# A change to a kernel

A Trainium2 kernel in raw Bass. Each change is traced through the code before it is run; then its result is given, and at the end why.

## The inputs

The reference program's inputs, by name, type and shape:

~~~text
L0_attn_x: float32 [2, 1024, 128]
L0_attn_Wq: float32 [128, 128]
L0_attn_Wk: float32 [128, 128]
L0_attn_Wv: float32 [128, 128]
L0_attn_Wo: float32 [128, 128]
L0_attn_Wd: float32 [1, 128]
L0_attn_bd: float32 [1]
L0_attn_out_scale: float32 [1]
L0_ffn_routers: float32 [4, 128, 16]
L0_ffn_W1: float32 [16, 128, 512]
L0_ffn_W2: float32 [16, 512, 128]
L1_attn_W_ctrl: float32 [128, 864]
L1_attn_b_ctrl: float32 [864]
L1_attn_W_block: float32 [64, 2, 2]
L1_attn_qconv_w: float32 [128, 4]
L1_attn_kconv_w: float32 [128, 4]
L1_attn_vconv_w: float32 [128, 4]
L1_attn_rms_m_w: float32 [8]
L1_attn_rms_v_w: float32 [128]
L1_attn_W_out: float32 [256, 128]
L1_attn_b_out: float32 [128]
L1_ffn_router_w: float32 [8, 128]
L1_ffn_router_b: float32 [8]
L1_ffn_expert_w: float32 [8, 128, 128]
L1_ffn_expert_b: float32 [8, 128]
~~~

## The kernel

This version passes the check below. Parts that the changes do not touch are left out, as marked.

~~~python
import math
import concourse.bass as bass
from concourse import mybir
from contextlib import ExitStack
F32 = mybir.dt.float32
BF16 = mybir.dt.bfloat16
I32 = mybir.dt.int32
ALU = mybir.AluOpType
ACT = mybir.ActivationFunctionType
AX_X = mybir.AxisListType.X
def build(nc, ins, out):
    x_in = ins["L0_attn_x"]
    B, S, D = x_in.shape
    P = 128
    N = B * S
    NT = N // P
    TB = S // P
    routers, W1, W2 = ins["L0_ffn_routers"], ins["L0_ffn_W1"], ins["L0_ffn_W2"]
    L, _, E = routers.shape
    FF = W1.shape[2]
    FC = FF // P
    NS = NT + E - 1
    SCALE = float(D) ** -0.5
    G = 4
    NG = NT // G
    R = 4
    PRE = R + (NS - R) % R
    XW = D + 2
    E1 = ins["L1_ffn_expert_w"].shape[0]
    HD = ins["L1_attn_rms_m_w"].shape[0]
    H = D // HD
    K = ins["L1_attn_qconv_w"].shape[1]
    NCTRL = ins["L1_attn_W_ctrl"].shape[1]
    sizes = [D, D // 2, D, D, D, D, H, H, D]
    OFF = [sum(sizes[:n]) for n in range(len(sizes) + 1)]
    HS = 2
    HP = H // HS
    DP = D // HS
    CH = P // HS
    C = N // CH
    NC = S // C
    CB = 512 // C
    SB = 512 // DP
    XN = 2 * HD * HP * HD
    QR = 4
    JP = P // DP
    CG = 4
    CS, SR = 2, 4
    NCS = NC // CS
    VL = 16
    VC = S // VL
    VP = VC // 2
    ORDER = (0, 2, 1, 3)
    LAG = 3
    VQ = VP // 2
    VFINAL = 2
    VADD = VFINAL + 9
    VSUM, VINV = VADD + 1, VADD + 4
    VPROJ = VINV + 1
    READS_AT = NC // 2 + LAG + 1
    LEN_AT, TURN_AT, PROJ_AT = READS_AT + 2, READS_AT + 5, READS_AT + 7
    ROUTE_AT = 1
    HALVES_AT = {4: (0, 1), 6: (2, 3), 7: (4, 5), 8: (6, 7), 15: (14, 15), 20: (20, 21),
                 **{t: (t - 1,) for t in range(9, 15)}, **{t: (t,) for t in range(16, 20)}, **{t: (t + 1,) for t in range(21, C - 1)}}
    EXPERTS_AT = {6: 1, 7: 2, 8: 3, 9: 4, 10: 5, 12: 6, 14: 7, 15: 8, 17: 9, 19: 10, **{2 * t - 2: t for t in range(11, NT)}}
    SUMS_AT = {5: 0, 7: 1, 8: 2, 9: 3, 11: 4, 13: 5, 15: 6, 16: 7, 18: 8, 20: 9, **{2 * t + 1: t for t in range(10, NT - 2)},
               2 * NT - 2: NT - 2, 2 * NT - 1: NT - 1}
    SELT_AT = 4
    BK_AT = 2
    VSTEPS = C - 12
    VPER = 3
    U_EV = 5 * NG + 3 * 2
    V_EV = U_EV + NG
    C_EV = V_EV + 2 * 2
    assert B * NC * HS == P and B * (D // 2) == P and OFF[-1] == NCTRL
    assert VPROJ + 2 * NG < NC and PROJ_AT + 1 < NC
    assert D == P and (NS - PRE) % R == 0 and PRE > R
    xs_dram = [nc.dram_tensor(f"sorted_x{l}", [NS * P, XW], F32, kind="Internal") for l in range(L)]
    y_dram = nc.dram_tensor("results", [N + NS * P, D], F32, kind="Internal")
    with ExitStack() as ctx:
        def sb(name, shape, dt=F32):
            return ctx.enter_context(nc.sbuf_tensor(name, shape, dt))
        def sem(name):
            return ctx.enter_context(nc.semaphore(name))
        PS = ctx.enter_context(nc.psum_tensor("PS", [P, 8, 512], F32))
        W1s = sb("W1s", [P, E * FF])
        W2s = sb("W2s", [P, E * FC * D])
        xres = sb("xres", [P, NT, D])
        xrow = sb("xrow", [P, NT, XW])
        xcur = xrow[:, :, 0:D]
        xT = sb("xT", [P, N])
        slotbuf = sb("slotbuf", [P, 4 * S])
        blank = slotbuf[:, 0:NS * XW].rearrange("p (t d) -> p t d", d=XW)
        qT = sb("qT", [P, N])
        kT = sb("kT", [P, N])
        vtok = sb("vtok", [P, NT, D])
        wdec = sb("wdec", [P, 2, S])
        swt = sb("swt", [P, 2, S])
        retT = sb("retT", [P, S])
        ident = sb("ident", [P, P])
# ... lines 101 to 104 left out
        after = sb("after", [P, P])
# ... lines 106 to 191 left out
        U = 2 * S
# ... lines 193 to 201 left out
        zneg = hbuf[:, :].rearrange("p (r t) -> p r t", r=2)
        Mt = mpl.rearrange("p r i (t c) -> p r i t c", t=VL)
        Zt = zneg.rearrange("p r (t c) -> p r t c", t=VL)
        Kc = qT[:, :].rearrange("p (t h i) -> p t h i", t=C, h=HP)
        Qc = kT[:, :].rearrange("p (t h i) -> p t h i", t=C, h=HP)
# ... lines 207 to 209 left out
        X = [v.rearrange("p (c h i) -> p c h i", h=HP, i=HD) for v in (xcur_f, u[0][:, 0:XN])]
# ... lines 211 to 216 left out
        PT = qT[:, 0:HD * CH].rearrange("p (i c) -> p i c", i=HD)
        QT = qT[:, HD * CH:2 * HD * CH].rearrange("p (j c) -> p j c", j=HD)
        QT0 = u[2][:, 0:HD * CH].rearrange("p (q m c) -> p q m c", q=HS, c=CH)
        Sall = kT[:, 0:HD * CH].rearrange("p (c j) -> p c j", j=HD)
        BD = u[3][:, U // 2:U // 2 + 2 * B * CG * DP].rearrange("p (n b c m) -> p n b c m", n=2, b=B, c=CG)
        BDS = u[3][:, 0:SR * B * CS * DP].rearrange("p (n b c m) -> p n b c m", n=SR, b=B, c=CS)
        gate = u[5].rearrange("p (t d) -> p t d", d=D)
        vproj = u[6].rearrange("p (t d) -> p t d", d=D)
        vT = u[7].rearrange("p (b t) -> p b t", b=B)
        vsq = slotbuf[:, 0:U].rearrange("p (r t) -> p r t", r=2)
        vstd, vinv = mx[:, :].rearrange("p (b t) -> p b t", b=B), first
# ... lines 228 to 235 left out
        def part_rows(q):
            return slice(q * DP, (q + 1) * DP)
        ld_x = [sem(f"ld_x{g}") for g in range(NG)]
        ld_small = sem("ld_small")
# ... lines 240 to 338 left out
        vec_done = sem("vec_done")
        v_ready = sem("v_ready")
        vsq_ready = sem("vsq_ready")
        vms_mm = sem("vms_mm")
# ... lines 343 to 363 left out
        TWO_PI = 2 * math.pi
        TWO_PI_HI = 6.28125
        TWO_PI_LO = TWO_PI - TWO_PI_HI
        PI_DOWN = 3.1415925
        ROUND = 1.5 * 2 ** 23
        y_tiles = y_dram[0:N, :].rearrange("(t p) d -> p t d", p=P)
        xs_tiles = [xs[:, :].rearrange("(t p) d -> p t d", p=P) for xs in xs_dram]
        USES = [(NS - r + R - 1) // R for r in range(R)]
        def passed(l, i, c):
            return i + (c // R + 1 + l * USES[c % R])
        x_tiles = x_in.rearrange("b (t p) d -> p (b t) d", p=P)
        @block.sync
        def _(sp):
# ... lines 377 to 392 left out
            def load(dst, src, **how):
                sp.dma_start(dst, src, **how).then_inc(ld_l1, 16)
# ... lines 395 to 403 left out
            for b in range(B):
                half = slice(b * D // 2, (b + 1) * D // 2)
                for n, part in ((0, OFF[0]), (2, OFF[2])):
                    load(pbias[half, n:n + 2], b_ctrl[part:part + D].rearrange("(p r) -> p r", r=2))
# ... lines 408 to 411 left out
            for q in range(HS):
                for j in range(HD):
                    rows = q * DP + j * HP
                    load(wo_m[rows:rows + HP, :], ins["L1_attn_W_out"][q * DP:(q + 1) * DP, :].rearrange("(h j) o -> j h o", h=HP)[j])
                for n in range(2):
                    a = OFF[6 + n] + q * HP
# ... lines 418 to 421 left out
            for l in range(L):
                def load_tile(i, c):
                    k = i * R + c
                    r = c % R
                    if c >= R:
                        sp.wait_ge(x_tr, k + (l * NS - R + 1))
                        sp.wait_ge(id_ready, k * 2 + 2 * (l * NS - R + 1))
                    src = xs_tiles[l][:, bass.ds(k, 1), :].rearrange("p t d -> p (t d)") if not isinstance(k, int) \
                        else xs_tiles[l][:, k, :]
                    sp.dma_start(xring[:, r, :], src).then_inc(ld_tile[r], 16)
# ... lines 432 to 439 left out
                for g in range(NG):
                    tt = slice(g * G, (g + 1) * G)
                    sp.dma_start(xcur[:, tt, :], y_tiles[:, tt, :]).then_inc(ld_tok[g], 16)
            sp.wait_ge(pads, 1)
# ... lines 444 to 451 left out
        def _(pool):
            seq = [0]
            def step(ins_):
                seq[0] += 1
                ins_.then_inc(pool_seq, 1)
                pool.wait_ge(pool_seq, seq[0])
# ... lines 458 to 513 left out
                def put(i, c):
                    k = i * R + c
                    r = c % R
                    ids, results = (k * 2 + 2 * (l * NS + 1), k + (l * NS + 1))
                    if not isinstance(k, int):
                        ids, results = pool.to_reg(ids), pool.to_reg(results)
                    pool.wait_ge(xs_cleared[l], 16)
                    pool.wait_ge(id_ready, ids)
                    pool.wait_ge(y_ev, results)
                    pool.indirect_dma_start(y_dram[:, :], bass.IndirectOffsetOnAxis(ap=slot_id[:, r:r + 1], axis=0),
                                            yring[:, r, :], None).then_inc(y_put[r], 16)
# ... lines 525 to 537 left out
            def vec_join(m, z, m0, z0, m_out, z_out, n, op):
                for r in range(2):
                    seq[0] += 1
                    pool.tensor_tensor(vprod[:, r, :, :, 0:n], m[:, r, :, :].unsqueeze(2).to_broadcast([P, 2, 2, n]),
                                       m0, ALU.mult).then_inc(pool_seq, 1)
                step(pool.tensor_tensor(yprod[:, :, :, 0:n], m, z0.unsqueeze(1).to_broadcast([P, 2, 2, n]), ALU.mult))
                seq[0] += 1
                pool.tensor_tensor(m_out, vprod[:, :, 0, :, 0:n], vprod[:, :, 1, :, 0:n], ALU.add).then_inc(pool_seq, 1)
                step(pool.tensor_tensor(ysum[:, :, 0:n], yprod[:, :, 0, 0:n], yprod[:, :, 1, 0:n], ALU.add))
                return pool.tensor_tensor(z_out, ysum[:, :, 0:n], z, op)
            def vec_step(t):
                step(vec_join(Mt[:, :, :, t, :], Zt[:, :, t, :], Mt[:, :, :, t - 1, :], Zt[:, :, t - 1, :],
                              Mt[:, :, :, t, :], Zt[:, :, t, :], VC, ALU.subtract))
            def vec_start(k):
                a, c = 4 * k, 4 * k + 4
                step(pool.tensor_tensor(yprod[:, :, :, 0], mquad[:, :, :, k], y0[:, :, a].unsqueeze(1).to_broadcast([P, 2, 2]),
                                        ALU.mult))
                step(pool.tensor_tensor(ysum[:, :, 0], yprod[:, :, 0, 0], yprod[:, :, 1, 0], ALU.add))
                step(pool.tensor_tensor(y0[:, :, c], ysum[:, :, 0], zquad[:, :, k], ALU.add))
            def vec_fill(stride):
                if stride == 4:
                    n, m, z = VQ, mpair[:, :, :, 0::2], zpair[:, :, 0::2]
                else:
                    n, m, z = VP, Mt[:, :, :, VL - 1, 0::2], Zt[:, :, VL - 1, 0::2]
                step(pool.tensor_tensor(yprod[:, :, :, 0:n], m, y0[:, :, 0::stride].unsqueeze(1).to_broadcast([P, 2, 2, n]), ALU.mult))
                step(pool.tensor_tensor(ysum[:, :, 0:n], yprod[:, :, 0, 0:n], yprod[:, :, 1, 0:n], ALU.add))
                return pool.tensor_tensor(y0[:, :, stride // 2::stride], ysum[:, :, 0:n], z, ALU.add)
            def squared_lengths(n):
                pool.wait_ge(sq_ready, NG * (n + 1))
                sq = squares_of[n].rearrange("p (m i) -> p m i", i=HD)
                step(pool.tensor_tensor(sq[:, :, 0:4], sq[:, :, 0:4], sq[:, :, 4:8], ALU.add))
                step(pool.tensor_tensor(sq[:, :, 0:2], sq[:, :, 0:2], sq[:, :, 2:4], ALU.add))
                pool.tensor_tensor(nstd[:, n, :], sq[:, :, 0], sq[:, :, 1], ALU.add).then_inc(len2_ready, 1)
# ... lines 571 to 587 left out
            for t in range(C):
# ... lines 589 to 593 left out
                if t < 4:
# ... lines 595 to 600 left out
                    if t == 3:
                        step(pool.tensor_scalar(Zt[:, :, 0, :], Zt[:, :, 0, :], -1.0, None, ALU.mult))
                elif t < 4 + VSTEPS:
                    for v in range(1 + (t - 4) * (VL - 1) // VSTEPS, 1 + (t - 3) * (VL - 1) // VSTEPS):
                        vec_step(v)
                elif t == 4 + VSTEPS:
                    m, z = Mt[:, :, :, VL - 1, :], Zt[:, :, VL - 1, :]
                    step(vec_join(m[:, :, :, 1::2], z[:, :, 1::2], m[:, :, :, 0::2], z[:, :, 0::2], mpair, zpair, VP, ALU.add))
                elif t == 5 + VSTEPS:
                    step(vec_join(mpair[:, :, :, 1::2], zpair[:, :, 1::2], mpair[:, :, :, 0::2], zpair[:, :, 0::2], mquad, zquad, VQ,
                                  ALU.add))
                    step(pool.memset(y0[:, :, 0], 0.0))
                elif t > 5 + VSTEPS:
                    for k in range(VPER * (t - 6 - VSTEPS), min(VPER * (t - 5 - VSTEPS), VQ - 1)):
                        vec_start(k)
# ... lines 616 to 620 left out
            def result_base(n):
                tt = slice(ORDER[n] * G, (ORDER[n] + 1) * G)
                pool.wait_ge(vp_ev, n + 1)
                pool.wait_ge(ysum_ev, NG)
                pool.wait_ge(gate_ev, NG)
                step(pool.tensor_tensor(vproj[:, tt, :], vproj[:, tt, :], obias[:, :].unsqueeze(1).to_broadcast([P, G, D]), ALU.add))
                step(pool.tensor_tensor(vproj[:, tt, :], vproj[:, tt, :], gate[:, tt, :], ALU.mult))
                pool.tensor_tensor(xres[:, tt, :], xres[:, tt, :], vproj[:, tt, :], ALU.add).then_inc(xg_ready, 1)
# ... lines 629 to 641 left out
        def _(dve):
            seq = [0]
            def step(ins_):
                seq[0] += 1
                ins_.then_inc(dve_seq, 1)
                dve.wait_ge(dve_seq, seq[0])
            def mark(ins_):
                seq[0] += 1
                ins_.then_inc(dve_seq, 1)
                return seq[0]
            def norm_mean(n, g):
                tt = slice(g * G, (g + 1) * G)
                if n == 0:
                    dve.wait_ge(ld_x[g], 16)
                else:
                    dve.wait_ge(ld_tok[g], 16 * L)
                    dve.wait_ge(attn_added, B * (TB // G))
                    step(dve.tensor_tensor(xres[:, tt, :], xres[:, tt, :], xcur[:, tt, :], ALU.add))
                step(dve.tensor_reduce(stat[:, 0, tt], xres[:, tt, :], AX_X, ALU.add))
                step(dve.tensor_scalar(stat[:, 0, tt], stat[:, 0, tt], 1.0 / D, None, ALU.mult))
                dve.tensor_tensor(xcur[:, tt, :], xres[:, tt, :], stat[:, 0, tt].unsqueeze(2).to_broadcast([P, G, D]),
                                  ALU.subtract).then_inc(centred, 1)
            def norm_var(n, g):
                tt = slice(g * G, (g + 1) * G)
                dve.wait_ge(squared, n * NG + g + 1)
                step(dve.tensor_reduce(stat[:, 1, tt], xT[:, g * 512:(g + 1) * 512].rearrange("p (t d) -> p t d", t=G),
                                       AX_X, ALU.add))
                dve.tensor_scalar(stat[:, 1, tt], stat[:, 1, tt], 1.0 / D, 1e-5, ALU.mult, ALU.add).then_inc(ln_var, 1)
            def norm_scale(n, g):
                tt = slice(g * G, (g + 1) * G)
                dve.wait_ge(ln_std, n * NG + g + 1)
                step(dve.reciprocal(stat[:, 1, tt], stat[:, 2, tt]))
                dve.tensor_tensor(xcur[:, tt, :], xcur[:, tt, :], stat[:, 1, tt].unsqueeze(2).to_broadcast([P, G, D]),
                                  ALU.mult).then_inc(layer_x, 1)
            def layernorm(n):
                for g in range(NG + 2):
                    if g < NG:
                        norm_mean(n, g)
                    if 1 <= g <= NG:
                        norm_var(n, g - 1)
                    if g >= 2:
                        norm_scale(n, g - 2)
                dve.wait_ge(layer_x, (n + 1) * NG)
# ... lines 685 to 724 left out
            def attention(b):
# ... lines 726 to 743 left out
                for g in range(TB // G):
                    dve.wait_ge(proj_mm, b * (TB // G) + g + 1)
                    tt = slice(b * TB + g * G, b * TB + (g + 1) * G)
                    dve.scalar_tensor_tensor(out=xres[:, tt, :], in0=PS[:, 6 + g, :].rearrange("p (t d) -> p t d", t=G),
                                             scalar=oscale[:, 0:1], in1=xres[:, tt, :],
# ... lines 749 to 783 left out
            for l in range(L):
# ... lines 785 to 791 left out
                if l < B:
                    attention(l)
                elif l == B:
                    prepare()
                if l == 0:
# ... lines 797 to 806 left out
            def bank():
                dve.wait_ge(pd_mm, job[0] + 1)
                job[0] += 1
                return PS[:, 6 + (job[0] - 1) % 2, :]
            def conv(n):
                o = post[n].rearrange("p (b t) -> p b t", b=B)
                if n:
                    dve.wait_ge(tap_ready, n)
                    parts = [slice(0, B)]
                else:
                    dve.wait_ge(pads, 1)
                    parts = [slice(b, b + 1) for b in range(B)]
                for b in parts:
                    if n == 0:
# ... lines 821 to 831 left out
            def unit(n, dst):
                dve.wait_ge(len_ready, n + 1)
                step(dve.reciprocal(nstd[:, n, :], nstd[:, n, :]))
                v = dst.rearrange("p t h i -> p (t h) i")
                dve.tensor_tensor(v, v, nstd[:, n, :].unsqueeze(2).to_broadcast([P, C * HP, HD]), ALU.mult).then_inc(unit_ready, 1)
                dve.wait_ge(unit_ready, n + 1)
# ... lines 838 to 861 left out
            SUM_AT = [(C // NT * G) * (g + 1) + 4 for g in range(NG - 1)]
            def expert_sum(g):
                tt = slice(g * G, (g + 1) * G)
                dve.wait_ge(ysum_mm, (g + 1) * G)
                dve.tensor_tensor(xres[:, tt, :], xres[:, tt, :], PS[:, 6 + g % 2, :].rearrange("p (t d) -> p t d", t=G),
                                  ALU.add).then_inc(ysum_ev, 1)
            def route2():
                dve.tensor_tensor(lg1[:, 0, :, :], bank()[:, 0:NT * E1].rearrange("p (t e) -> p t e", t=NT),
                              rb1[:, :].unsqueeze(1).to_broadcast([P, NT, E1]), ALU.add).then_inc(pd_ev, 1)
                dve.wait_ge(pd_ev, job[0])
                step(dve.tensor_reduce(mx[:, :], lg1[:, 0, :, :], AX_X, ALU.max))
                dve.tensor_tensor(lg1[:, 1, :, :], lg1[:, 0, :, :], mx[:, :].unsqueeze(2).to_broadcast([P, NT, E1]),
                                  ALU.subtract).then_inc(sh1, 1)
                dve.wait_ge(sh1, 1)
# ... lines 876 to 888 left out
            T_, R_ = slice(0, HD), slice(HD, 2 * HD)
            for t in range(C):
                x, xn = X[t % 2], X[(t + 1) % 2]
                v = Vc[:, t, :, :].rearrange("p h j -> p j h")
                key = Kc[:, t, :, :].unsqueeze(1).to_broadcast([P, HD, HP, HD])
                bkey = bKc[:, t, :, :].unsqueeze(1).to_broadcast([P, HD, HP, HD])
                if t == 0:
                    pred_t = mark(dve.tensor_copy(pred[:, T_, :], Kc[:, 0, :, :].rearrange("p h i -> p i h")))
                    pred_r = mark(dve.tensor_scalar(pred[:, R_, :], v, -1.0, None, ALU.mult))
                    dve.wait_ge(dve_seq, pred_t)
                    outer_t = mark(dve.tensor_tensor(tmp[:, T_, :, :], pred[:, T_, :].unsqueeze(3).to_broadcast([P, HD, HP, HD]),
                                                     bkey, ALU.mult))
                else:
                    dve.wait_ge(x_new, 2 * t)
                    prod_r = mark(dve.tensor_tensor(tmp[:, R_, :, :], x[:, R_, :, :], key, ALU.mult))
                    dve.wait_ge(dve_seq, prod_t)
                    pred_t = mark(dve.tensor_reduce(pred[:, T_, :], tmp[:, T_, :, :], AX_X, ALU.add))
                    dve.wait_ge(dve_seq, prod_r)
                    sum_r = mark(dve.tensor_reduce(pred[:, R_, :], tmp[:, R_, :, :], AX_X, ALU.add))
                    dve.wait_ge(dve_seq, pred_t)
                    outer_t = mark(dve.tensor_tensor(tmp[:, T_, :, :], pred[:, T_, :].unsqueeze(3).to_broadcast([P, HD, HP, HD]),
                                                     bkey, ALU.mult))
                    dve.wait_ge(dve_seq, sum_r)
                    pred_r = mark(dve.tensor_tensor(pred[:, R_, :], pred[:, R_, :], v, ALU.subtract))
                if t == ROUTE_AT:
                    route2()
                elif t == ROUTE_AT + 2:
                    choose2()
                elif t in SUM_AT:
                    expert_sum(SUM_AT.index(t))
                dve.wait_ge(dve_seq, outer_t)
                dve.wait_ge(ax_ready, t + 1)
                if t >= 2:
                    dve.wait_ge(r_ready, t - 1)
                dve.tensor_tensor(xn[:, T_, :, :], aX[:, T_, :, :], tmp[:, T_, :, :], ALU.subtract).then_inc(x_new, 1)
                dve.wait_ge(dve_seq, pred_r)
                outer_r = mark(dve.tensor_tensor(tmp[:, R_, :, :], pred[:, R_, :].unsqueeze(3).to_broadcast([P, HD, HP, HD]),
                                                 bkey, ALU.mult))
                if t < C - 1:
                    dve.wait_ge(x_new, 2 * t + 1)
                    prod_t = mark(dve.tensor_tensor(tmp[:, T_, :, :], xn[:, T_, :, :],
                                                    Kc[:, t + 1, :, :].unsqueeze(1).to_broadcast([P, HD, HP, HD]), ALU.mult))
                dve.wait_ge(dve_seq, outer_r)
                dve.tensor_tensor(xn[:, R_, :, :], aX[:, R_, :, :], tmp[:, R_, :, :], ALU.subtract).then_inc(x_new, 1)
            def vec_final(n):
                r, i = n // 4, n // 2 % 2
                if n == 0:
                    dve.wait_ge(vec_done, 1)
                t4 = sinp.rearrange("p (t c) -> p t c", t=VL)
                if n % 2 == 0:
                    step(dve.tensor_tensor(t4, Mt[:, r, i, :, :], y0[:, i, :].unsqueeze(1).to_broadcast([P, VL, VC]), ALU.mult))
                elif i == 0:
                    step(dve.tensor_tensor(Zt[:, r, :, :], Zt[:, r, :, :], t4, ALU.add))
                else:
                    for b in range(B):
                        rows = slice(b * P // B, (b + 1) * P // B)
                        dve.tensor_tensor(vT[r * P // 2:(r + 1) * P // 2, b, :].rearrange("p (c t) -> p t c", t=VL),
                                          Zt[rows, r, :, :], t4[rows, :, :], ALU.add).then_inc(v_ready, 1)
                    dve.wait_ge(v_ready, B * (r + 1))
            dve.wait_ge(trans_mm, 1)
            dve.tensor_copy(QT0.rearrange("p q m c -> p m q c"),
                            PS[:, 6, :].rearrange("p (m q c) -> p m q c", q=HS, c=CH)).then_inc(qt0_ready, 1)
            dve.wait_ge(trans_ev, 4)
            for b in range(B):
                dve.tensor_tensor(BD[:, 0, b, :, :].rearrange("p c (i h) -> p c i h", h=HP),
                                  PT[:, :, b * NC:b * NC + CG].rearrange("p i c -> p c i").unsqueeze(3).to_broadcast([P, CG, HD, HP]),
                                  headin[:, :].unsqueeze(1).unsqueeze(1).to_broadcast([P, CG, HD, HP]),
                                  ALU.mult).then_inc(bd_first, 1)
            dve.wait_ge(trans_ev, 5)
            dve.wait_ge(s0_ready, 1)
            for b in range(B):
                dve.tensor_copy(Sall[:, b * NC + 1, :], QT[:, :, b * NC]).then_inc(s_ready[b], 1)
            def reads(n):
                half = ORDER[n]
                dve.wait_ge(corr_mm, B * (NC // 2 if half % 2 == 0 else NC))
                src = PS[:, half, :].rearrange("p (c t) -> p c t", t=C)
                cc = slice(half * (CH // NG), (half + 1) * (CH // NG))
                dve.tensor_tensor(oT[:, half * 512:(half + 1) * 512].rearrange("p (c t) -> p c t", t=C), src,
                                  olocT[:, :, cc].rearrange("p t c -> p c t"), ALU.add).then_inc(o_ready, 1)
            def lengths(n):
                half = ORDER[n]
                dve.wait_ge(ostd_ready, n + 1)
                dve.reciprocal(oinv[:, half * G * H:(half + 1) * G * H],
                               ostd[:, half * G * H:(half + 1) * G * H]).then_inc(oinv_ready, 1)
            def normed(n):
                half = ORDER[n]
                dve.wait_ge(o_ready, n + 1)
                dve.wait_ge(oinv_tr, n + 1)
                cols = slice(half * 512, (half + 1) * 512)
                dve.scalar_tensor_tensor(out=mT[:, cols], in0=oT[:, cols], scalar=wmcol[:, 0:1], in1=PS[:, half, :],
                                         op0=ALU.mult, op1=ALU.mult).then_inc(m_ready, 1)
            def result(n):
                half = ORDER[n]
                tt = slice(half * G, (half + 1) * G)
                dve.wait_ge(out_mm, n + 1)
                dve.wait_ge(xg_ready, n + 1)
                step(dve.tensor_tensor(xcur[:, tt, :], PS[:, half, :].rearrange("p (t d) -> p t d", t=G), gate[:, tt, :], ALU.mult))
                dve.tensor_tensor(xres[:, tt, :], xres[:, tt, :], xcur[:, tt, :], ALU.add).then_inc(x3_ready, 1)
            for c in range(1, NC - 1):
                for b in range(B):
                    dve.wait_ge(scan_mm[b], c)
                    dve.tensor_tensor(Sall[:, b * NC + c + 1, :], PS[:, 4 + b, 0:HD], QT[:, :, b * NC + c],
                                      ALU.add).then_inc(s_ready[b], 1)
                if c == 1:
                    expert_sum(NG - 1)
                elif VFINAL <= c < VFINAL + 8:
                    vec_final(c - VFINAL)
                elif c == VADD:
                    dve.wait_ge(vsq_ready, 2 * B)
                    dve.tensor_tensor(vsq[:, 0, :], vsq[:, 0, :], vsq[:, 1, :], ALU.add).then_inc(vadd_ready, 1)
                elif c == VINV:
                    dve.wait_ge(vstd_ready, 1)
                    dve.reciprocal(vinv[:, :], mx[:, :]).then_inc(vinv_ready, 1)
                for n in range(2):
                    if c == READS_AT + n:
                        reads(n)
                    elif c == LEN_AT + n:
                        lengths(n)
                    elif c == TURN_AT + n:
                        normed(n)
            g = NCS - 1
            dve.wait_ge(corr_mm, B * CS * (g - SR + 1))
            for b in range(B):
                dve.wait_ge(s_ready[b], NC - 1)
                c0 = b * NC + g * CS
                dve.tensor_tensor(BDS[:, g % SR, b, :, :].rearrange("p c (j h) -> p (c j) h", h=HP),
                                  Sall[:, c0:c0 + CS, :].rearrange("p c j -> p (c j)").unsqueeze(2).to_broadcast([P, CS * HD, HP]),
                                  headin[:, :].unsqueeze(1).to_broadcast([P, CS * HD, HP]),
                                  ALU.mult).then_inc(bds_last, 1)
            reads(2)
            reads(3)
            result(0)
            result(1)
            lengths(2)
            lengths(3)
            normed(2)
            normed(3)
            result(2)
            result(3)
        @block.scalar
        def _(act):
            def norm_squares(n, g):
                act.wait_ge(centred, n * NG + g + 1)
                act.activation(xT[:, g * 512:(g + 1) * 512].rearrange("p (t d) -> p t d", t=G),
                               xcur[:, g * G:(g + 1) * G, :], ACT.Square).then_inc(squared, 1)
            def norm_roots(n, g):
                tt = slice(g * G, (g + 1) * G)
                act.wait_ge(ln_var, n * NG + g + 1)
                act.activation(stat[:, 2, tt], stat[:, 1, tt], ACT.Sqrt).then_inc(ln_std, 1)
            def tokens_T(l, g):
                act.wait_ge(xt_tr, l * NG + g + 1)
                act.activation(xT[:, g * 512:(g + 1) * 512], PS[:, g % 2, :], ACT.Copy).then_inc(xt_ready, 1)
# ... lines 1041 to 1045 left out
            def qkv():
                for n in range(3 * NG):
                    act.wait_ge(qkv_mm, n + 1)
                    bank = PS[:, 5 + n % 3, :]
                    if n < 2 * NG:
                        dst = (qT, kT)[n // NG][:, (n % NG) * 512:(n % NG + 1) * 512]
                    else:
                        g = n - 2 * NG
                        dst = vtok[:, g * G:(g + 1) * G, :].rearrange("p t d -> p (t d)")
                    act.activation(dst, bank, ACT.Copy).then_inc(qkv_ready, 1)
# ... lines 1056 to 1106 left out
            def bank():
                act.wait_ge(pa_mm, job[0] + 1)
                job[0] += 1
                return PS[:, 2 + (job[0] - 1) % 4, :]
            def plane(n, dst, func):
                by_chunk = dst.rearrange("p (t c) -> p c t", t=VL)
                for h in range(S // 512):
                    act.activation(by_chunk[:, h * 512 // VL:(h + 1) * 512 // VL, :], bank().rearrange("p (c t) -> p c t", t=VL),
                                   func, bias=pbias[:, n:n + 1]).then_inc(pa_ev, 1)
            def ctrl(n, g):
                b, a = g // (S // 512), K - 1 + g % (S // 512) * 512
                act.activation(pre[:, n, b, a:a + 512], bank(), ACT.Identity, bias=cbias[:, n:n + 1]).then_inc(pa_ev, 1)
            def first_tap(n):
                act.wait_ge(pads, 1)
                act.activation(post[n].rearrange("p (b t) -> p b t", b=B), pre[:, n, :, 0:S], ACT.Copy,
                               scale=taps[:, n, 0:1]).then_inc(tap_ready, 1)
            def silu(n):
                act.wait_ge(conv_done, n + 1)
                act.activation(post[n], post[n], ACT.Silu).then_inc(post_ready, 1)
            def chunked(n, dst):
                for g in range(NG):
                    o = bank()
                    act.activation(squares_of[n][:, g * 512:(g + 1) * 512], o, ACT.Square).then_inc(sq_ready, 1)
                    act.activation(dst[:, g * SB:(g + 1) * SB, :, :].rearrange("p t h i -> p (t h i)"), o, ACT.Copy).then_inc(pa_ev, 1)
            def lengths(n):
                act.wait_ge(len2_ready, n + 1)
                act.activation(nstd[:, n, :], nstd[:, n, :], ACT.Sqrt, bias=eps_kq[:, 0:1]).then_inc(len_ready, 1)
# ... lines 1134 to 1167 left out
            def decayed(t):
                for h in range(HP):
                    o = act.activation(aX[:, :, h, :], X[t % 2][:, :, h, :],
                                       ACT.Copy, scale=ab[:, t, h:h + 1])
                o.then_inc(ax_ready, 1)
# ... lines 1173 to 1177 left out
            def reads_evac(g):
                if g == 0:
                    act.wait_ge(planes_ready, 1)
                act.wait_ge(rT_mm, G * (g + 1))
                tt = slice(g * G, (g + 1) * G)
                bank = PS[:, g % 4, :].rearrange("p (t q c) -> p q t c", t=G, q=HS)
                for n, dst in enumerate((qeffT, olocT)):
                    for q in range(HS):
                        o = act.activation(dst[part_rows(q), tt, :], bank[part_rows(n), q, :, :], ACT.Copy)
                o.then_inc(rT_ev, 1)
            def expert_scale(n):
                t = n // 2
                if t >= 2:
                    act.wait_ge(ysum_mm, t - 1)
                act.wait_ge(y1_mm, t + 1)
                act.wait_ge(sel_ready, 1)
                for e in range(n % 2 * (E1 // 2), (n % 2 + 1) * (E1 // 2)):
                    o = act.activation(scaled[:, t % 2, e, :], PS[:, 4 + e // 4, e % 4 * D:(e % 4 + 1) * D], ACT.Copy,
                                       scale=sel[:, t, e:e + 1])
                if n % 2:
                    o.then_inc(y1_ev, 1)
            for t in range(C):
                if t:
                    act.wait_ge(x_new, 2 * t)
                    decayed(t)
                if t % G == 2 and t > G:
                    reads_evac(t // G - 1)
                if 2 <= t < 2 + NG:
# ... lines 1206 to 1226 left out
            PTb = PT.rearrange("p i (b c) -> p b c i", b=B)
            def vec_proj(half):
                act.wait_ge(vp_mm, half + 1)
                act.wait_ge(vinv_ready, 1)
                g = ORDER[half]
                for t in range(g * G, (g + 1) * G):
                    o = act.activation(vproj[:, t, :], PS[:, 6 + half % 2, t % G * D:(t % G + 1) * D],
                                       ACT.Copy, scale=vinv[:, t:t + 1])
                o.then_inc(vp_ev, 1)
            def squares(n):
                half = ORDER[n]
                act.wait_ge(o_ready, n + 1)
                act.activation(osq[:, half * 512:(half + 1) * 512], oT[:, half * 512:(half + 1) * 512],
                               ACT.Square).then_inc(osq_ready, 1)
            def roots(n):
                half = ORDER[n]
                act.wait_ge(oms_mm, n + 1)
                act.activation(ostd[:, half * G * H:(half + 1) * G * H], PS[:, half, 0:G * H], ACT.Sqrt,
                               bias=eps_col[:, 0:1]).then_inc(ostd_ready, 1)
            def spread(n):
                half = ORDER[n]
                act.wait_ge(oinv_ready, n + 1)
                act.activation(oinvx[:, half * 512:(half + 1) * 512].rearrange("p (n j h) -> p n j h", j=HD, h=HP),
                               oinv[:, half * G * H:(half + 1) * G * H].rearrange("p (n h) -> p n h", h=HP)
                               .unsqueeze(2).to_broadcast([P, G * HS, HD, HP]), ACT.Copy).then_inc(oinvx_ready, 1)
            def blocks(g):
                if g >= 2:
                    for b in range(B):
                        act.wait_ge(scan_mm[b], CG * (g - 1) - 1)
                for h in range(HP):
                    o = act.activation(BD[:, g % 2, :, :, h::HP], PTb[:, :, g * CG:(g + 1) * CG, :],
                                       ACT.Copy, scale=headin[:, h:h + 1])
                o.then_inc(bd_ready, 1)
            def vec_square(r):
                for b in range(B):
                    act.wait_ge(v_ready, B * r + b + 1)
                    act.activation(vsq[b * P // B:(b + 1) * P // B, r, :], vT[r * P // 2:(r + 1) * P // 2, b, :],
                                   ACT.Square).then_inc(vsq_ready, 1)
            blocks(1)
            reads_evac(C // G - 1)
            blocks(2)
            vec_square(0)
            blocks(3)
            vec_square(1)
            blocks(4)
            act.wait_ge(vms_mm, 1)
            act.activation(vstd[:, :], PS[:, 6, 0:NT].rearrange("p (t b) -> p b t", b=B), ACT.Sqrt,
                           bias=eps_col[:, 0:1]).then_inc(vstd_ready, 1)
            blocks(5)
            vec_proj(0)
            vec_proj(1)
            blocks(6)
            squares(0)
            vec_proj(2)
            squares(1)
            roots(0)
            spread(0)
            roots(1)
            vec_proj(3)
            spread(1)
            blocks(7)
            for n in range(2, NG):
                squares(n)
            for n in range(2, NG):
                roots(n)
                spread(n)
        @block.tensor
        def _(pe):
            def tokens_T(l, g):
                if l % L == 0:
                    pe.wait_ge(layer_x, l // L * NG + g + 1)
                else:
                    pe.wait_ge(ld_tok[g], 16 * l)
                if g >= 2:
                    pe.wait_ge(xt_ready, l * NG + g - 1)
                for t in range(G):
                    m = pe.transpose(PS[:, g % 2, t * P:(t + 1) * P], xcur[:, g * G + t, :], ident[:, :])
                m.then_inc(xt_tr, 1)
            def logits(l):
                ne = E + 1 if l == 0 else E
                rhs = rw0[:, :] if l == 0 else rw[:, l, :]
                for t in range(NT):
                    if t % G == 0:
                        pe.wait_ge(xt_ready, l * NG + t // G + 1)
                    m = pe.matmul(PS[:, 2, t * ne:(t + 1) * ne], xT[:, t * P:(t + 1) * P], rhs, start=True, stop=True)
                m.then_inc(logits_mm, 1)
            def ranks(l):
                pe.wait_ge(hot_ready, l + 1)
                pe.matmul(PS[:, 3, 0:NT * E], ltri[:, :], hot[:, :, :].rearrange("p t e -> p (t e)"),
                          start=True, stop=False)
                for t in range(NT - 1):
                    later = PS[:, 3, (t + 1) * E:NT * E].rearrange("p (t e) -> p t e", e=E)
                    pe.matmul(later, ones_bf[:, :], hot[:, t:t + 1, :].to_broadcast([P, NT - 1 - t, E]),
                              start=False, stop=(t == NT - 2))
                for t in range(NT):
                    m = pe.matmul(PS[:, 4, 0:E], ones_bf[:, :], hot[:, t, :], start=(t == 0), stop=(t == NT - 1))
                m.then_inc(rank_mm, 1)
            def qkv():
                pe.wait_ge(w_ready, 1)
                for n in range(3 * NG):
                    if n >= 3:
                        pe.wait_ge(qkv_ready, n - 2)
                    bank = PS[:, 5 + n % 3, :]
# ... lines 1330 to 1340 left out
                def scores(j):
                    n = b * TB + TB - 1 - j
                    if n >= 2:
                        pe.wait_ge(sw_ready, n - 1)
                    w = (j + 1) * P
                    s0 = (b * TB + j) * P
                    for h in range(0, w, 512):
                        e = min(w, h + 512)
                        m = pe.matmul(PS[:, 2 * (n % 2) + h // 512, 0:e - h], kT[:, s0:s0 + P],
                                      qT[:, b * S + h:b * S + e], start=True, stop=True)
                    m.then_inc(score_mm, 1)
                def retrieve(j):
                    n = b * TB + TB - 1 - j
                    pe.wait_ge(sw_ready, n + 1)
                    w = (j + 1) * P
                    for h in range(0, w, 512):
                        e = min(w, h + 512)
                        m = pe.matmul(PS[:, 4 + h // 512, 0:e - h], vtok[:, b * TB + j, :], swt[:, n % 2, h:e],
                                      start=(j == TB - 1), stop=(j == h // P))
                    m.then_inc(ret_mm, 1)
# ... lines 1361 to 1373 left out
            def prepare():
                pe.wait_ge(ld_l1, LD_L1)
                pe.wait_ge(pos_ready, B + 1)
                for n in range(2):
                    for e in range(4):
                        m = pe.transpose(PS[:, 6 + n, e * D:(e + 1) * D], ew_raw[:, n * 4 + e, :], ident[:, :])
                    m.then_inc(pd_mm, 1)
                pe.wait_ge(diag_ready, HS)
                pe.wait_ge(pd_ev, 1)
                pe.matmul(PS[:, 6, 0:1], wmrow16[0:1, :, :, :].rearrange("p q i h -> p (q i h)"), ident[0:1, 0:1],
                          start=True, stop=True).then_inc(pd_mm, 1)
                pe.wait_ge(pd_ev, 3)
# ... lines 1386 to 1410 left out
            for l in range(L):
# ... lines 1412 to 1422 left out
                if l < B:
                    attention(l)
                    pe.wait_ge(attn_added, (l + 1) * (TB // G))
                elif l == B:
                    prepare()
                for k in range(PRE):
# ... lines 1429 to 1436 left out
            def abank():
                n = aj[0]
                aj[0] += 1
                if n >= 4:
                    pe.wait_ge(pa_ev, n - 3)
                return PS[:, 2 + n % 4, :]
            def dbank():
                n = dj[0]
                dj[0] += 1
                pe.wait_ge(pd_ev, n - 1)
                return PS[:, 6 + n % 2, :]
            def plane(first_col, stride):
                for h in range(S // 512):
                    o = abank()
                    for b in range(B):
                        m = pe.matmul(o[b * 64:(b + 1) * 64, :], wc[:, first_col:first_col + 63 * stride + 1:stride],
                                      xT[:, b * S + h * 512:b * S + (h + 1) * 512], start=True, stop=True)
                    m.then_inc(pa_mm, 1)
            def ctrl(part, g):
                pe.matmul(abank(), wc[:, OFF[part]:OFF[part + 1]], xT[:, g * 512:(g + 1) * 512],
                          start=True, stop=True).then_inc(pa_mm, 1)
            def by_step(v, t):
                return v.rearrange("p (c t) -> p t c", t=C)[:, t, :]
            def chunks(n):
                pe.wait_ge(post_ready, n + 1)
                for g in range(NG):
                    o = abank()
                    for t in range(SB):
                        v = by_step(post[n], g * SB + t)
                        pe.transpose(o[part_rows(0), t * DP:(t + 1) * DP], v[part_rows(0), :], ident[part_rows(0), part_rows(0)])
                        for q in range(1, HS):
                            m = pe.matmul(o[part_rows(q), t * DP:(t + 1) * DP], v[part_rows(q), :],
                                          ident[part_rows(q), part_rows(q)], start=True, stop=True)
                    m.then_inc(pa_mm, 1)
# ... lines 1471 to 1500 left out
            def experts(t):
                if t:
                    pe.wait_ge(y1_ev, t)
                for n in range(E1 * D // 512):
                    m = pe.matmul(PS[:, 4 + n, :], xT[:, t * P:(t + 1) * P], ewT[:, n * 512:(n + 1) * 512],
                                  start=True, stop=True)
                m.then_inc(y1_mm, 1)
            def expert_sum(t):
                pe.wait_ge(y1_ev, t + 1)
                g, n = t // G, t % G
                if t == 0:
                    pe.wait_ge(selT_ev, 1)
                    pe.wait_ge(ld_ebias, 16 * G)
                if n == 0 and g >= 2:
                    pe.wait_ge(ysum_ev, g - 1)
                if n == 0 and g == 1:
                    pe.wait_ge(gate_ev, NG)
                o = PS[:, 6 + g % 2, n * D:(n + 1) * D]
                for e in range(E1):
                    pe.matmul(o, ident[:, :], scaled[:, t % 2, e, :], start=(e == 0), stop=False)
                pe.matmul(o, selT[:, g * P:(g + 1) * P], ebias[:, n, :], start=False, stop=True).then_inc(ysum_mm, 1)
            def transitions():
# ... lines 1523 to 1536 left out
                for q in range(HS):
                    for j in range(JP):
                        cols = slice(j * 512 // JP, (j + 1) * 512 // JP)
                        o = pe.matmul(PS[part_rows(q), 0, cols], perm[:, j * DP:(j + 1) * DP],
                                      QT0[:, q, :, :].rearrange("p m c -> p (m c)"), start=True, stop=True)
                o.then_inc(trans_mm, 1)
            def reads(t, part=range(HD)):
                g = t // G
                if t % G == 0 and g >= 4:
                    pe.wait_ge(rT_ev, g - 3)
                pe.wait_ge(r_ready, t + 1)
                for i in part:
                    m = pe.matmul(PS[:, g % 4, (t % G) * P:(t % G + 1) * P],
                                  qX[t % QR].rearrange("p c h i -> p (c h) i")[:, :, i], ident[:, :],
                                  start=(i == 0), stop=(i == HD - 1))
                if part.stop == HD:
                    m.then_inc(rT_mm, 1)
# ... lines 1554 to 1579 left out
            def correct(b, c):
                g = c // CS
                if c == 0 and b == 0:
                    pe.wait_ge(rT_ev, C // G)
                if c % CS == 0:
# ... lines 1585 to 1593 left out
            def vec_squares(tiles):
                pe.wait_ge(vadd_ready, 1)
                pe.wait_ge(ysum_ev, NG)
                for t in tiles:
                    m = pe.matmul(PS[:, 6, t * B:(t + 1) * B], vsq[:, 0, t * P:(t + 1) * P], seqmean[:, :], start=True, stop=True)
                if t == TB - 1:
                    m.then_inc(vms_mm, 1)
            def vec_proj(n, tiles):
                if n == 0:
                    pe.wait_ge(vstd_ready, 1)
                if n >= 2:
                    pe.wait_ge(vp_ev, n - 1)
                b = n % 2
                for t in tiles:
                    tb = ORDER[n] % 2 * G + t
                    m = pe.matmul(PS[:, 6 + b, t * D:(t + 1) * D], vT[:, b, tb * P:(tb + 1) * P], wo_v[:, :],
                                  start=True, stop=True)
                if t == G - 1:
                    m.then_inc(vp_mm, 1)
            def mean_squares(n):
                half = ORDER[n]
                pe.wait_ge(osq_ready, n + 1)
                for t in range(G):
                    tt = half * G + t
                    m = pe.matmul(PS[:, half, t * H:(t + 1) * H], osq[:, tt * P:(tt + 1) * P], headmean[:, :],
                                  start=True, stop=True)
                m.then_inc(oms_mm, 1)
            def turn(n):
                half = ORDER[n]
                pe.wait_ge(oinvx_ready, n + 1)
                for t in range(G):
                    tt = half * G + t
                    m = pe.transpose(PS[:, half, t * P:(t + 1) * P], oinvx[:, tt * P:(tt + 1) * P], ident[:, :])
                m.then_inc(oinv_tr, 1)
            def project(n):
                half = ORDER[n]
                pe.wait_ge(m_ready, n + 1)
                for t in range(G):
                    tt = half * G + t
                    m = pe.matmul(PS[:, half, t * D:(t + 1) * D], mT[:, tt * P:(tt + 1) * P], wo_m[:, :], start=True, stop=True)
                m.then_inc(out_mm, 1)
            reads(C - 1, range(0, HD // 2))
            pe.wait_ge(trans_ev, 5)
            for c in range(1, NC - 1):
                if c == 1:
                    pe.wait_ge(bd_first, B)
                elif c % CG == 0:
                    pe.wait_ge(bd_ready, c // CG)
                for b in range(B):
# ... lines 1643 to 1653 left out
                if VPROJ <= c < VPROJ + 2 * NG:
                    n, k = (c - VPROJ) // 2, (c - VPROJ) % 2
                    vec_proj(n, range(k * G // 2, (k + 1) * G // 2))
                for n in range(2):
                    if c == READS_AT + 1 + n:
                        mean_squares(n)
                    elif c == TURN_AT - 1 + n:
                        turn(n)
                    elif n == 0 and c == PROJ_AT - 1:
                        project(0)
            for c in range(NC - 1 - LAG, NC):
# ... lines 1665 to 1673 left out
_INS = ["L0_attn_x", "L0_attn_Wq", "L0_attn_Wk", "L0_attn_Wv", "L0_attn_Wo", "L0_attn_Wd", "L0_attn_bd",
# ... lines 1675 to 1678 left out
_TRANSPOSED = ["L1_ffn_router_w"]
_OUTS = [((2, 1024, 128), "float32")]
def kernel(**inputs):
# ... lines 1682 to 1687 left out
    for name in _INS:
        a = _np.ascontiguousarray(_np.asarray(inputs[name]).T if name in _TRANSPOSED else inputs[name])
        arrays[f"in_{name}_dram"] = a
        args[name] = nc.dram_tensor(f"in_{name}_dram", a.shape, _mybir.dt.from_np(a.dtype), kind="ExternalInput").ap()
    outs = []
    for i, (shape, dtype) in enumerate(_OUTS):
        dt = _mybir.dt.from_np(_np.dtype(dtype))
        outs.append(nc.dram_tensor(f"out_{i}_dram", shape, dt, kind="ExternalOutput").ap())
# ... lines 1696 to 1699 left out
~~~

## The check

Each version is built for the chip and then run in the instruction-level simulator with its race detector on. The run must end, and the outputs must be finite and agree with the reference within bounds. A version can fail by a data race, a semaphore race, a deadlock, NaN or inf, wrong values, a read of memory that it has not written, or a refusal by the build. The simulator fills memory that was never written with NaN and refuses most reads of bytes that still belong to an earlier tile.

## Change 1, to the kernel above

~~~diff
--- before.py
+++ after.py
@@ -54,7 +54,7 @@
     LAG = 3
     VQ = VP // 2
     VFINAL = 2
-    VADD = VFINAL + 9
+    VADD = VFINAL + 2 * (3 + B) + 1
     VSUM, VINV = VADD + 1, VADD + 4
     VPROJ = VINV + 1
     READS_AT = NC // 2 + LAG + 1
@@ -931,20 +931,22 @@
                 dve.wait_ge(dve_seq, outer_r)
                 dve.tensor_tensor(xn[:, R_, :, :], aX[:, R_, :, :], tmp[:, R_, :, :], ALU.subtract).then_inc(x_new, 1)
             def vec_final(n):
-                r, i = n // 4, n // 2 % 2
-                if n == 0:
+                r, n = n // (3 + B), n % (3 + B)
+                if r == 0 and n == 0:
                     dve.wait_ge(vec_done, 1)
                 t4 = sinp.rearrange("p (t c) -> p t c", t=VL)
-                if n % 2 == 0:
+                if n in (0, 2):
+                    i = n // 2
                     step(dve.tensor_tensor(t4, Mt[:, r, i, :, :], y0[:, i, :].unsqueeze(1).to_broadcast([P, VL, VC]), ALU.mult))
-                elif i == 0:
+                elif n == 1:
                     step(dve.tensor_tensor(Zt[:, r, :, :], Zt[:, r, :, :], t4, ALU.add))
                 else:
-                    for b in range(B):
-                        rows = slice(b * P // B, (b + 1) * P // B)
-                        dve.tensor_tensor(vT[r * P // 2:(r + 1) * P // 2, b, :].rearrange("p (c t) -> p t c", t=VL),
-                                          Zt[rows, r, :, :], t4[rows, :, :], ALU.add).then_inc(v_ready, 1)
-                    dve.wait_ge(v_ready, B * (r + 1))
+                    b = n - 3
+                    rows = slice(b * P // B, (b + 1) * P // B)
+                    dve.tensor_tensor(vT[r * P // 2:(r + 1) * P // 2, b, :].rearrange("p (c t) -> p t c", t=VL),
+                                      Zt[rows, r, :, :], t4[rows, :, :], ALU.add).then_inc(v_ready, 1)
+                    if b == B - 1:
+                        dve.wait_ge(v_ready, B * (r + 1))
             dve.wait_ge(trans_mm, 1)
             dve.tensor_copy(QT0.rearrange("p q m c -> p m q c"),
                             PS[:, 6, :].rearrange("p (m q c) -> p m q c", q=HS, c=CH)).then_inc(qt0_ready, 1)
@@ -991,7 +993,7 @@
                                       ALU.add).then_inc(s_ready[b], 1)
                 if c == 1:
                     expert_sum(NG - 1)
-                elif VFINAL <= c < VFINAL + 8:
+                elif VFINAL <= c < VADD - 1:
                     vec_final(c - VFINAL)
                 elif c == VADD:
                     dve.wait_ge(vsq_ready, 2 * B)
~~~

### Trace

1. The diff, hunk by hunk.
- Hunk 1: `VADD` becomes `VFINAL + 2 * (3 + B) + 1`. `VSUM`, `VINV` and `VPROJ` derive from it, and the assert `VPROJ + 2 * NG < NC` reads `VPROJ`.
- Hunk 2: `vec_final` is cut into 3 + B steps for each `r` instead of 4, and the `vT` write is now one `b` per step. It touches `t4`, `Mt`, `Zt`, `y0`, `vT`, `vec_done`, `v_ready` and `dve_seq`.
- Hunk 3: the window for `vec_final` in the Vector scan loop becomes `VFINAL <= c < VADD - 1`.

2. Constants. B = 2, S = 1024 and D = 128 give N = 2048, NT = 16, NG = 4, CH = 64, C = 32, NC = 32 and CG = 4.
- Before: VADD = 11, VSUM = 12, VINV = 15, VPROJ = 16.
- After: VADD = 13, VSUM = 14, VINV = 17, VPROJ = 18.
- Unchanged: READS_AT = 20, LEN_AT = 22, TURN_AT = 25, PROJ_AT = 27.
- The assert gives 18 + 8 = 26 < 32 and holds. No shape, buffer or engine changes, so no space sum is needed.

3. Does `vec_final` still compute the same values? c runs from 2 to 11 and n from 0 to 9.
- r = 0: c = 2 multiplies with i = 0, c = 3 adds into `Zt`, c = 4 multiplies with i = 1, c = 5 writes b = 0 (`v_ready` 1), c = 6 writes b = 1 (`v_ready` 2, then waits for 2).
- r = 1: c = 7 to 11 repeat this. `v_ready` reaches 3 at c = 10 and 4 at c = 11.
- The overwrite of `t4` at c = 7 follows `dve.wait_ge(v_ready, B * (r + 1))` at c = 6, which covers both readers. The reads at c = 5 and 6 follow the `step` at c = 4.
- Both inputs use the same `rows`, so they start in one quadrant. The operations and increments equal the old ones, and this hunk closes.

4. The queues that now interleave differently. The Scalar order is fixed by the text: `blocks(3)`, `vec_square(1)`, `blocks(4)`, the wait on `vms_mm` with the Sqrt, `blocks(5)`, `vec_proj(0)`, `vec_proj(1)`, `blocks(6)`, `squares(0)`, `vec_proj(2)`. The Trainium skill, "PSUM — Partial Sum Buffer", states that the ScalarE and VectorE queues are strict FIFO, so an unmet wait holds everything behind it.
- TensorE executes `pe.wait_ge(bd_ready, c // CG)` at the top of each c divisible by 4.
- `blocks(g)` gives the g-th increment of `bd_ready`, since `blocks(1)` is the first call and group 0 uses `bd_first`.
- Vector waits `dve.wait_ge(scan_mm[b], c)` at the top of its trip c.
- The line that increments `scan_mm` and the call of `vec_squares` lie in lines 1643 to 1653, which are left out.

5. Can `blocks(4)` be reached? TensorE at c = 12 needs `bd_ready` 3. `vec_square(0)` needs `v_ready` 1 and 2 from Vector c = 5 and 6, which need `scan_mm` 6. TensorE needs only `blocks(2)` until c = 12, and `blocks(3)` needs `scan_mm` 7. `vec_square(1)` needs `v_ready` 4 from Vector c = 11, which needs `scan_mm` 11, below TensorE's c = 12. `blocks(4)` needs `scan_mm` 11 and is wanted at c = 16. These are all met.

6. VADD and the Sqrt. Vector c = 13 waits for `vsq_ready` 4, which `vec_square(1)` supplies ahead of `blocks(4)`. Scalar then waits for `vms_mm`, which precedes `blocks(5)`, wanted at TensorE c = 20. Vector c = 17 waits for `vstd_ready`. Where `vec_squares` finishes is not printed, so whether `vms_mm` arrives in time is left open. The trace goes on as if it does.

7. `vec_proj` on TensorE, with `n, k = (c - VPROJ) // 2, (c - VPROJ) % 2`. `vp_mm` is incremented only under `if t == G - 1`, that is at k = 1.
- Before: n = 0 ran at c = 16 and 17, n = 1 at c = 18 and 19, n = 2 at 20 and 21, n = 3 at 22 and 23.
- After: n = 0 runs at c = 18 and 19, n = 1 at 20 and 21, n = 2 at 22 and 23, n = 3 at 24 and 25.
- `vp_mm` 1 comes at c = 19, before the c = 20 wait. At c = 20 `bd_ready` 5 comes from `blocks(5)`, which precedes Scalar `vec_proj(0)`.
- `vp_mm` 2 comes at c = 21. Scalar `vec_proj(1)` also needs `vinv_ready` from Vector c = 17, then `blocks(6)` needs `scan_mm` 19. It is wanted at c = 24, and nothing blocks it.

8. TensorE c = 21 also runs `mean_squares(0)` (`READS_AT + 1`), after the `vec_proj` block of the same trip. It waits for `osq_ready` 1 from Scalar `squares(0)`, which lies behind `vec_proj(1)` and `blocks(6)`. `vp_mm` 2 is issued earlier in that trip, so Scalar passes `vec_proj(1)`. `squares(0)` needs `o_ready` 1 from Vector c = 20, which needs `scan_mm` 20 and `corr_mm` 32. This link holds narrowly.

9. TensorE c = 22: can `mean_squares(1)` proceed?
- `vec_proj(2, range(0, 2))` waits for `vp_ev` 1, which is met. It ends with t = 1, so `vp_mm` stays at 2.
- Then `c == READS_AT + 1 + n` holds for n = 1, and `mean_squares(1)` executes `pe.wait_ge(osq_ready, n + 1)`, a wait for 2.
- The second increment of `osq_ready` comes from Scalar `squares(1)`, which the text places directly after `vec_proj(2)`.
- Scalar `vec_proj(2)` begins with `act.wait_ge(vp_mm, half + 1)`, a wait for 3.
- The third increment of `vp_mm` belongs to n = 2, k = 1, at c = 18 + 5 = 23, behind the TensorE wait at c = 22.
- In the passing version that increment came at c = 21, ahead of the wait, which agrees with the old constants.

TensorE waits on Scalar and Scalar waits on TensorE. `squares` is the only printed source of `osq_ready` and `vec_proj` the only printed source of `vp_mm`, so the cycle forms on every schedule.

10. Can a race come first? Bank 6 is read by the Sqrt and then written by `vec_proj(0)` after `pe.wait_ge(vstd_ready, 1)`. Its reuse for n = 2 follows `vp_ev` 1. Bank 7 is written for n = 1, later in TensorE order than `vec_squares`, which waits for `ysum_ev` NG. `vinv` is written after `vstd_ready` and read after `vinv_ready`. `vproj` is read by GpSimd after `vp_ev`. Each of these keeps its wait. Vector stops too, at c = 23 on `scan_mm`, or at c = 22 on its own waits.

11. Weighing. The build should accept the kernel, since the assert holds and the operands are unchanged. The rewritten `vec_final` is ordered and computes the same values. No new race shows in the printed lines before c = 22. The cycle between `mean_squares(1)` and Scalar `vec_proj(2)` is certain and rests on printed lines only. The open point of step 6 could only stop the run earlier in the same manner. The run is expected to stop in a deadlock.

Verdict before the run: it deadlocks (chance of passing: 2 in 100).

### Result

The version deadlocked.

~~~text
DeadlockException: Deadlock detected!
simulate(): machine quiescent with 50 timeline(s) still parked — deadlock:
  core 0 I-1753: parked on SemWait { wait: SyncWait { sync_type: semaphore, id: 208, ant_name: Some("s_ready0"), wait_mode: sem_ge_imm, wait_value: Some(25), wait_reg: None }, receive_overhead_ns: 35 }
  core 0 I-4327: parked on SemWait { wait: SyncWait { sync_type: semaphore, id: 234, ant_name: Some("ostd_ready"), wait_mode: sem_ge_imm, wait_value: Some(1), wait_reg: None }, receive_overhead_ns: 7 }
  core 0 I-485: parked on SemWait { wait: SyncWait { sync_type: semaphore, id: 240, ant_name: Some("x3_ready"), wait_mode: sem_ge_imm, wait_value: Some(1), wait_reg: None }, receive_overhead_ns: 0 }
[cut]
~~~

## Trying a fix

Step 9 found this cycle. In the message, cut after three entries, I-4327's wait for `ostd_ready` 1 is Vector `lengths(0)`; its source `roots(0)` sits behind the blocked Scalar `vec_proj(2)`. Moving that call behind `spread(0)` frees `osq_ready` 2 and keeps the new `vec_final` steps and `VADD`.

~~~diff
--- before.py
+++ after.py
@@ -1280,8 +1280,8 @@
             blocks(6)
             squares(0)
-            vec_proj(2)
             squares(1)
             roots(0)
             spread(0)
+            vec_proj(2)
             roots(1)
             vec_proj(3)
~~~

`squares(1)`, `roots(0)` and `spread(0)` need TensorE only up to c = 21 and Vector up to c = 22, so TensorE can reach `vp_mm` 3 at c = 23. `vp_mm` 4 comes at c = 25 ahead of `turn(1)` in the same trip, so `vec_proj(3)` can stay before `spread(1)`. No count or buffer changes. The remaining risk is a left-out GpSimd order in which `result_base` waits for the later `vp_ev` before work that the scan needs. Chance of passing: 85 in 100.

The patched version passed the check.

The pass confirms that the cycle is gone; the patched version was not run on a chip. The patch cures the fault and keeps the change. Printed lines suggest that moving `squares(1)` alone would do; no run tested that. The `vproj` rows that Scalar `vec_proj(2)` writes, group `ORDER[2]` = 1, now wait for `spread(0)`. The forecast's "TensorE only up to c = 21" holds for direct waits: `lengths(0)` follows `scan_mm` 22, likely from trip 22.

## Why change 1 failed

The rule comes from the code and from the Trainium skill, "PSUM — Partial Sum Buffer": ScalarE's queue is strict FIFO, so nothing passes an unmet wait. Before the change, TensorE issued the third `vp_mm` increment one trip ahead of `mean_squares(1)`, which protected the Scalar order. A chip would hang too, since no order of execution meets both waits.

The trace in hindsight. Step 9 decided the case and holds. Step 10 left Vector's stop open between c = 23 and c = 22; the message fixes it at c = 22. That position settles step 6, since Vector passed `vstd_ready` at c = 17, so `vms_mm` arrived in time. It also settles the wait for `corr_mm` 32 in step 8. Steps 5, 7 and 8 rested on left-out lines for when `scan_mm` and `corr_mm` are incremented. The trace named no second fault, and the patched version showed none in the check.

To carry over. When a schedule constant shifts the loop trip at which one engine issues a job, recompute the trip of each increment it makes. Then walk the consumer engine's fixed call list and check that nothing queued behind the delayed wait is needed by the producer before it makes the awaited increment, in an earlier trip or earlier in the same trip.
